# A change to a kernel

A Trainium2 kernel in raw Bass. Each change is traced through the code before it is run; then its result is given, and at the end why.

## The inputs

The reference program's inputs, by name, type and shape:

~~~text
x: float32 [64, 32, 256]
ctx_1024: float32 [64, 257, 256]
mask_BxS2_bf1: bool [64, 257]
L0_xattn_ln_x_g: float32 [256]
L0_xattn_ln_x_b: float32 [256]
L0_xattn_ln_l_g: float32 [256]
L0_xattn_ln_l_b: float32 [256]
L0_xattn_qn_g: float32 [64]
L0_xattn_kn_g: float32 [64]
L0_xattn_Wq: float32 [256, 1024]
L0_xattn_Wkv: float32 [256, 2048]
L0_xattn_Wout: float32 [1024, 256]
L0_xattn_bout: float32 [256]
L0_attn_Wq: float32 [256, 256]
L0_attn_Wk: float32 [256, 256]
L0_attn_Wv: float32 [256, 256]
L0_attn_Wo: float32 [256, 256]
L0_attn_qn_w: float32 [16]
L0_attn_kn_w: float32 [16]
L0_ffn_gate_w: float32 [256, 64]
L0_ffn_shared_gate_w: float32 [256, 1]
L0_ffn_shared_gate_up_w: float32 [256, 1024]
L0_ffn_shared_down_w: float32 [512, 256]
L0_ffn_expert_gate_up_w: float32 [64, 256, 256]
L0_ffn_expert_down_w: float32 [64, 128, 256]
L1_xattn_wq: float32 [256, 16, 64]
L1_xattn_wk: float32 [256, 16, 64]
L1_xattn_wv: float32 [256, 16, 64]
L1_xattn_wo: float32 [16, 64, 256]
L1_xattn_bo: float32 [256]
L1_attn_c_attn_w: float32 [768, 256]
L1_attn_c_attn_b: float32 [768]
L1_attn_q2l_w: float32 [32, 16]
L1_attn_q2l_b: float32 [32]
L1_attn_kv2l_w: float32 [32, 16]
L1_attn_kv2l_b: float32 [32]
L1_attn_l2o_w: float32 [16, 32]
L1_attn_l2o_b: float32 [16]
L1_attn_wqk_w: float32 [32, 32]
L1_attn_wqk_b: float32 [32]
L1_attn_cproj_w: float32 [256, 256]
L1_attn_cproj_b: float32 [256]
L1_ffn_weight: float32 [256, 256]
L1_ffn_aux_weight1: float32 [256, 256]
L1_ffn_aux_weight2: float32 [256, 256]
L1_ffn_bias: float32 [256]
~~~

## The kernel

This version passes the check below. Parts that the changes do not touch are left out, as marked.

~~~python
from collections import namedtuple
from contextlib import ExitStack, contextmanager
import numpy as np
import concourse.bass as bass
from concourse import mybir
F32 = mybir.dt.float32
BF16 = mybir.dt.bfloat16
U32 = mybir.dt.uint32
F32R = mybir.dt.float32r
U8 = mybir.dt.uint8
ALU = mybir.AluOpType
ACT = mybir.ActivationFunctionType
AX = mybir.AxisListType
P = 128
B, S, D = 64, 32, 256
NT = B * S // P
BT = P // S
FC = D // P
# ... lines 19 to 25 left out
NG = B // GB
# ... lines 27 to 38 left out
        self.nc, self.dram, self.used = nc, dram, []
        self.all = ctx.enter_context(nc.psum_tensor("banks", [P, 8, 512], F32))
        self.bank = [self.all[:, 2 * i:2 * i + 2, :] for i in range(4)]
        self.X = ctx.enter_context(nc.sbuf_tensor("residual", [P, NT, D], F32))
        self.ident = ctx.enter_context(nc.sbuf_tensor("ident", [P, P], F32))
# ... lines 44 to 54 left out
    def memory(self):
        with ExitStack() as stack:
            yield stack
# ... lines 58 to 60 left out
    def psum(self, i):
        return self.bank[i // 2][:, i % 2, :]
    def buffers(self, stack, **shapes):
        made = {}
        for name, (shape, dtype) in shapes.items():
            made[name] = stack.enter_context(self.nc.sbuf_tensor(f"{name}_{self.nc.next_id()}", shape, dtype))
        return named(made)
    def sems(self, stage, names):
        return named({n: self.semaphore(f"{stage}_{n}") for n in names.split()})
    def several(self, stage, name, count):
        return [self.semaphore(f"{stage}_{name}{i}") for i in range(count)]
# ... lines 72 to 76 left out
def row_stats(nc, dve, rows, stats, mean_var, stats_done, aggr_done, base=0):
# ... lines 78 to 87 left out
    def __init__(self, kit, stage, stack):
        self.kit, self.nc = kit, kit.nc
        self.m = kit.buffers(stack, stats=([P, 6], F32), pair=([P, 2], F32), mv=([P, NT, 2], F32), rstd=([P, NT], F32))
        self.s = kit.sems(f"{stage}_norm", "stats aggr kept eps rstd passed passed_pool")
# ... lines 92 to 99 left out
    def root(self, pool, first, count, calls):
        pool.wait_ge(self.s.kept, first + count)
        part = slice(first, first + count)
        inv_root(self.nc, pool, self.kit.neg_half[:, 0:count], self.m.rstd[:, part], self.m.mv[:, part, 1], 1.0, LN_EPS, ALU.add, self.s.eps, calls + 1, self.s.rstd)
    def ready(self, dve, count=1):
        dve.wait_ge(self.s.rstd, count)
    def rows(self, out, n, rstd=None):
        rstd = self.m.rstd[:, bass.ds(n, 1)] if rstd is None else rstd
        return self.nc.vector.tensor_scalar(out, self.kit.X[:, n, :], self.m.mv[:, n, 0:1], rstd, ALU.subtract, ALU.mult)
# ... lines 109 to 119 left out
def past(engine, sem, value):
    if not isinstance(value, int) or value > 0:
        engine.wait_ge(sem, value)
# ... lines 123 to 128 left out
        self.kit, self.weights = kit, weights
# ... lines 130 to 149 left out
        for at, rows in ((0, d.lat_hi_b[n]), (S, d.lat_lo_b[n]), (2 * S, d.lat_hi_b[n]), (PARTS * S, d.last_parts[n])):
            engine.dma_start(self.m.tails[at:at + rows.shape[0], j % 2, :].bitcast(F32), rows).then_inc(self.stack_in[j % 2], 16)
def keyed_vector(front, dve):
    kit, nc, m, s, wk = front.kit, front.kit.nc, front.m, front.s, front.weights.mk
# ... lines 154 to 192 left out
    kit, nc, m, s, wk = front.kit, front.kit.nc, front.m, front.s, front.weights.mk
# ... lines 194 to 209 left out
    return named(dict(rstd=rstd, key_norms=key_norms, last_key=last_key))
def keyed_scalar(front, act):
    kit, nc, m, s, wk = front.kit, front.kit.nc, front.m, front.s, front.weights.mk
# ... lines 213 to 238 left out
    kit, nc, m, s, wk = front.kit, front.kit.nc, front.m, front.s, front.weights.mk
# ... lines 240 to 297 left out
    return named(dict(rows_T=rows_T, keys=keys, key_sums=key_sums, sums_T=sums_T, norms_T=norms_T, spread=spread))
def latent_queries(kit, cross, front, ahead):
    nc, d = kit.nc, kit.dram
    X = kit.X
# ... lines 302 to 318 left out
        s = kit.sems("lat", "norm_in w_in wk_in last_in valid_in half set ident16 stats aggr eps r1 r1sq var2 r2 r gain cent ln_ready hi lo lnT_ps lnT k_ps k_sq k_copied kss "
                     "q_ps q_sq q_copied qss rq_scaled rq rk_scaled rk qh kh qT_ps qT_low qT_high kT_ps kT last_cent passed lastn last_hi last3 lastT_ps lastT kl_ps kl_sq "
                     "kl_copied kl_ss rkl_scaled rkl klh klT_ps klT masked mask_out last_out sel_in high split")
        x_in = kit.several("lat", "x_in", XP)
        ln_stored, qT_stored, kT_stored = kit.pair("lat", "ln_stored"), kit.pair("lat", "qT_stored"), kit.pair("lat", "kT_stored")
        def past(engine, sem, value):
            if not isinstance(value, int) or value > 0:
                engine.wait_ge(sem, value)
        with nc.Block(no_gpsimd_drain=True) as block:
# ... lines 328 to 330 left out
                def rows(i):
                    part = slice(i * NT // XP, (i + 1) * NT // XP)
                    sp.dma_start(X[:, part, :], x_tiles[:, part, :]).then_inc(x_in[i], 16)
# ... lines 334 to 613 left out
                def rows_T(n, k):
                    act.wait_ge(s.lnT_ps, n + 1)
                    nc.scalar.copy(m.lnT[:, k].rearrange("p f t -> p (f t)"), kit.psum(0)[:, 0:FC * P]).then_inc(s.lnT, 1)
# ... lines 617 to 643 left out
                def last_rows():
                    act.wait_ge(s.lastn, 1)
                    for i in range(2):
                        nc.scalar.copy(m.last3[:, i, :], m.lastn[:]).then_inc(s.last_hi, 1)
                    act.wait_ge(s.lastT_ps, 1)
                    nc.scalar.copy(m.lastT[:], kit.psum(0)[:, 0:FC * B].rearrange("p (f t) -> p f t", f=FC)).then_inc(s.lastT, 1)
# ... lines 650 to 704 left out
                def rows_T(n, k):
                    pe.wait_ge(s.ln_ready, n + 1)
                    past(pe, s.lnT, n)
                    for f in range(FC):
                        mm = nc.tensor.transpose(kit.psum(0)[:, f * P:(f + 1) * P], m.ln[:, k, f * P:(f + 1) * P], kit.ident[:])
                    mm.then_inc(s.lnT_ps, 1)
                def product(lhsT, rows, bank, w, done):
                    for half in range(2):
                        for f in range(FC):
                            mm = nc.tensor.matmul(kit.psum(bank + half)[0:rows, :], lhsT[:, f, :], w[:, f, half * 512:(half + 1) * 512], start=(f == 0), stop=(f == FC - 1))
                    mm.then_inc(done, 1)
# ... lines 716 to 808 left out
class CrossWeights:
    def __init__(self, kit, stack, stage, keyed):
        self.kit, self.keyed = kit, keyed
        self.m = kit.buffers(stack, wv=([P, FC, INNER], F32), wo=([P, NP_, D], F32), bo=([P, D], F32))
        if keyed:
            self.mk = kit.buffers(stack, wk_hi=([P, FC, INNER], F32R), wk_lo=([P, FC, INNER], F32R), sel=([P, 2, P], BF16),
                                  g_x=([P, D], F32), b_x=([P, D], F32), heads=([P, 2, S], F32))
            self.loaded, self.count = kit.semaphore(f"{stage}_loaded"), 16 * 6
        else:
            self.mp = kit.buffers(stack, wkT=([P, NP_, D], F32))
            self.first, self.first_count = kit.semaphore(f"{stage}_first"), 16 * 2
            self.loaded, self.count = kit.semaphore(f"{stage}_loaded"), 16 * 2
# ... lines 821 to 835 left out
def cross_keyed(kit, stage, weights, front, plain, after):
    nc, d = kit.nc, kit.dram
    X, wm, wk = kit.X, weights.m, weights.mk
    RB, QB, KEYS, ROWS, TAIL, NK = front.RB, front.QB, front.KEYS, front.ROWS, front.TAIL, front.NK
# ... lines 840 to 863 left out
        with nc.Block(no_gpsimd_drain=True) as block:
# ... lines 865 to 1189 left out
def cross_plain(kit, stage, kept, weights, plain, norm, turning, after):
    nc, d = kit.nc, kit.dram
    X, wm, wkT = kit.X, weights.m, weights.mp.wkT
    RB, TB = 4, 4
    HALF = HC // 2
    GN = GT // P
    with kit.memory() as st:
# ... lines 1197 to 1219 left out
        def past(engine, sem, value):
            if value > 0:
                engine.wait_ge(sem, value)
# ... lines 1223 to 1227 left out
        with nc.Block(no_gpsimd_drain=True) as block:
            @block.sync
            def _(sp):
                def rows(n):
                    past(sp, s.diff, n - RB + 1)
                    sp.dma_start(m.rows[:, n % RB], d.ctx[n, 0:KF * P, :].rearrange("(c p) d -> p c d", p=P)).then_inc(rows_in[n % RB], 16)
                    sp.dma_start(m.last[:, n % RB, :], d.ctx[n, KF * P:CTX, :].to_broadcast([P, D])).then_inc(rows_in[n % RB], 16)
                    past(sp, s.mix1, n - TB + 1)
                    sp.dma_start(m.rowsT[:, n % TB], d.ctxT[n].rearrange("(f p) k -> p f k", p=P)).then_inc(rowsT_in[n % TB], 16)
# ... lines 1237 to 1247 left out
            def _(dve):
# ... lines 1249 to 1315 left out
                def last(g):
# ... lines 1317 to 1328 left out
                    if g + 1 < NG:
                        for i in range(GN):
                            after.tile(dve, g * GN + i, s.x_add, g * GN + i + 1)
# ... lines 1332 to 1349 left out
            def _(pool):
# ... lines 1351 to 1360 left out
                def bias(g):
                    for i in range(GN):
                        t = g * GN + i
                        pool.wait_ge(s.xl, t + 1)
                        nc.gpsimd.tensor_tensor(X[:, t, :], X[:, t, :], wm.bo[:], ALU.add).then_inc(s.biased, 1)
# ... lines 1366 to 1377 left out
                def ahead(g, j):
# ... lines 1379 to 1414 left out
            def _(act):
                def rows_T(u, tiles):
                    act.wait_ge(s.xlT_ps, u + 1)
                    nc.scalar.copy(m.xlT[:, :, span(tiles)], kit.psum(6).rearrange("p (f t) -> p f t", f=FC)[:, :, span(tiles)]).then_inc(s.xlT, 1)
# ... lines 1419 to 1434 left out
                def mixed(n, j):
                    for f, done in enumerate((s.mix0, s.mix1)):
                        act.wait_ge(s.mix_ps, n * FC + (f + 1))
                        nc.scalar.activation(m.mix[:, f, :, j * S:(j + 1) * S], kit.bank[3][:, f, :].rearrange("p (h q) -> p h q", h=H), ACT.Identity,
                                             bias=m.rowsT[:, n % TB, f, CTX - 1:CTX]).then_inc(done, 1)
# ... lines 1440 to 1463 left out
                def last(g):
# ... lines 1465 to 1483 left out
            def _(pe):
# ... lines 1485 to 1558 left out
                def project(g):
                    pe.wait_ge(s.mix0, (g + 1) * GB)
                    pe.wait_ge(s.mix1, (g + 1) * GB)
                    for i in range(NP_ // 2):
                        if i >= 2:
                            pe.wait_ge(s.o_dve if i % 2 else s.o_act, g * (NP_ // 4) + i // 2)
                        for pr in (2 * i, 2 * i + 1):
                            for half in range(2):
                                h = 2 * pr + half
                                for f in range(FC):
                                    mm = nc.tensor.matmul(spread[half * DH:(half + 1) * DH, i % 2, (pr % 2) * GT:(pr % 2 + 1) * GT],
                                                          wm.wv[:, f, h * DH:(h + 1) * DH], m.mix[:, f, h, :], start=(f == 0), stop=(f == FC - 1),
                                                          skip_group_check=True)
# ... lines 1572 to 1621 left out
class PlainWeights:
    rotary = False
    def __init__(self, kit, stack, later, queries_in):
        self.kit, self.flat = kit, kit.buffers(later, flat=([P, FC * 4 * D], F32)).flat
        gain = kit.buffers(stack, gain=([P, 2, 2], F32)).gain
        cut = FC * 3 * D
        self.m = named({"w": self.flat[:, 0:cut].rearrange("p (f n) -> p f n", f=FC), "wo": self.flat[:, cut:].rearrange("p (f n) -> p f n", f=FC), "gain": gain})
        self.queries, self.queries_in = self.flat[:].rearrange("p (f n) -> p f n", f=FC), queries_in
        self.zeroed, self.loaded, self.count = kit.semaphore("plain_zeroed"), kit.semaphore("plain_loaded"), 16 * (4 + 4 * BT)
    def zero(self, pool):
        self.kit.nc.gpsimd.memset(self.m.gain[:], 0.0).then_inc(self.zeroed, 1)
    def load(self, engine):
# ... lines 1634 to 1644 left out
class RotaryWeights:
    rotary = True
    def __init__(self, kit, stack):
        self.kit = kit
        self.m = kit.buffers(
            stack, wo=([P, FC, D], F32), bo=([P, D], F32), cos=([P, 16], F32), sin=([P, 2, 16], F32), causal=([P, S], F32), wqk=([P, P], F32), wqkb=([P, 1], F32),
            w=([P, FC, QKV], F32), b=([P, QKV], BF16))
        self.zeroed, self.loaded, self.count = kit.semaphore("rotary_zeroed"), kit.semaphore("rotary_loaded"), 16 * (5 + 8)
# ... lines 1653 to 1655 left out
    def load(self, engine):
# ... lines 1657 to 1664 left out
class RotaryProducts:
    def __init__(self, kit, stack, weights):
        self.kit, self.out = kit, weights
        self.m = kit.buffers(
            stack, cw=([P, 6, D], F32), cb=([P, 6], F32), rep=([P, 2, 32], F32), bd=([P, 2, 8, 32], F32), blk=([P, P], F32),
            kvr=([32, 8, 16], F32), lor=([32, 8, 16], F32), kvb=([32, 1], F32), qlb=([P, 32], F32), klb=([P, 32], F32), lob=([P, 16], F32),
            cbb=([P, 6, P], F32), bdv=([P, P], F32), kvbb=([32, P], F32), b=([P, QKV], F32), rest=([P, QKV], F32), high=([P, QKV], BF16), mid=([P, QKV], BF16))
        self.count = 16 * 11
        self.s = kit.sems("rotary_w", "loaded m2_ps bd bdv cbb out_ps out0 out1 ready high rest mid parts")
    def load(self, engine):
# ... lines 1675 to 1683 left out
        nc, kit, m, s, w = self.kit.nc, self.kit, self.m, self.s, self.out.m.w
# ... lines 1685 to 1696 left out
        nc, kit, s, w = self.kit.nc, self.kit, self.s, self.out.m.w
# ... lines 1698 to 1702 left out
        nc, kit, m, s = self.kit.nc, self.kit, self.m, self.s
# ... lines 1704 to 1710 left out
    def high(self, act):
        nc, m, s, bias = self.kit.nc, self.m, self.s, self.out.m.b
# ... lines 1713 to 1716 left out
    def rest(self, dve):
# ... lines 1718 to 1721 left out
    def mid(self, act):
        nc, m, s, bias = self.kit.nc, self.m, self.s, self.out.m.b
# ... lines 1724 to 1726 left out
    def low(self, dve):
        nc, m, s, bias = self.kit.nc, self.m, self.s, self.out.m.b
# ... lines 1729 to 1732 left out
    def products(self, pe):
        nc, kit, m, s = self.kit.nc, self.kit, self.m, self.s
# ... lines 1735 to 1739 left out
        def rows(c):
            return m.bdv[:] if c >= 4 else m.bd[:, c // 2].rearrange("p a b -> p (a b)")
# ... lines 1742 to 1749 left out
        for c in range(6):
            wide = P if c >= 4 else 256
            out = kit.psum(1 + c // 2)[:, (c % 2) * wide:(c % 2 + 1) * wide]
            mm = nc.tensor.matmul(out, m.cbb[:, c, :], rows(c), start=True, stop=(c < 4))
# ... lines 1754 to 1760 stand in the diff
    LS = S ** -0.5
    EV = D // H
    VB = 5
    QK = 1024 if rotary else 512
    WIDTH, PARTS_Q = (2 * H * S, 1) if rotary else (2 * H * 16, 2)
    GN = GT // P
    with kit.stage() as st:
        m = kit.buffers(
            st, xl=([P, 2, D], F32), xlT=([P, 2, FC, P], F32), qk=([P, 2, WIDTH], F32), v=([P, VB, H, S], F32), qkT=([P, 2, WIDTH], F32), qT=([P, 2, H * S], F32),
            score=([P, H, S], F32), top=([P, H], F32), prob=([P, H, S], F32), mass=([P, H], F32), rmass=([P, H], F32), pT=([P, 2, H, S], F32), yT=([P, FC, P], F32))
        if rotary:
            r = kit.buffers(st, one=([P, P], BF16), causal=([P, HC, S], BF16),
                            lat=([P, 2 * H, S], F32), turn=([P, 2 * H, S], F32), qb=([P, 1], F32))
# ... lines 1774 to 1777 left out
        s = kit.sems(stage, "zero one masked gain qb xl xlT_ps xlT qk_ps v_ps sq raw v ss scaled rss lat cosed turned qk qkT qrT_ps qT s_ps "
# ... lines 1779 to 1784 left out
        def past(engine, sem, value):
            if value > 0:
                engine.wait_ge(sem, value)
        def steps(step):
            for n in range(-6, NT + 1):
                step(n, lambda i: 0 <= n + i < NT)
        with nc.Block(no_gpsimd_drain=True) as block:
# ... lines 1792 to 1797 stand in the diff
                def rows(n):
                    past(dve, s.xlT_ps, n - 1)
                    norm.rows(m.xl[:, n % 2, :], n).then_inc(s.xl, 1)
                def key_sums(n):
                    dve.wait_ge(s.sq, n + 1)
                    past(dve, s.rss, n)
                    nc.vector.tensor_reduce(r.ss[:], r.sq[:].rearrange("p (h e) -> p h e", e=16), AX.X, ALU.add).then_inc(s.ss, 1)
                def cosines(n):
                    past(dve, s.qkT, n - 1)
                    for done, i in ((0, 1), (1, 0)):
                        dve.wait_ge(s.qk_ps, n * 2 + i + 1)
                        if done:
                            dve.wait_ge(s.lat, n * 2 + 1)
                        nc.vector.tensor_tensor(m.qk[:, n % 2, i * H * S:(i + 1) * H * S].rearrange("p (h i e) -> p h i e", h=H, e=2),
                                                kit.psum(2 + i).rearrange("p (h i e) -> p h i e", h=H, e=2),
                                                wm.cos[:].unsqueeze(1).unsqueeze(3).to_broadcast([P, H, 16, 2]), ALU.mult).then_inc(s.cosed, 1)
# ... lines 1814 to 1828 left out
                def shifted(n):
                    dve.wait_ge(s.s_ps, n + 1)
                    nc.vector.tensor_reduce(m.top[:].rearrange("p (a c) -> p a c", a=BT), score, AX.X, ALU.max).then_inc(s.top, 1)
                    dve.wait_ge(s.top, n + 1)
                    past(dve, s.p, n)
                    nc.vector.tensor_tensor(m.score[:].rearrange("p (a c) k -> p a c k", a=BT), score,
                                            m.top[:].rearrange("p (a c) -> p a c", a=BT).unsqueeze(3).to_broadcast([P, BT, HC, S]), ALU.subtract).then_inc(s.shift, 1)
                def softmax(n):
                    dve.wait_ge(s.p, n + 1)
                    nc.vector.tensor_reduce(m.mass[:], m.prob[:], AX.X, ALU.add).then_inc(s.mass, 1)
# ... lines 1839 to 1843 left out
                    past(dve, s.y_ps, n - 1)
                    nc.vector.transpose(m.pT[:, n % 2].rearrange("p h q -> p (h q)"), m.prob[:].rearrange("p h k -> p (h k)")).then_inc(s.pT, 1)
                def add(n):
                    dve.wait_ge(s.o_ps, n + 1)
# ... lines 1848 to 1858 stand in the diff
                        add(n - 1)
                    if has(1):
                        softmax(n + 1)
                    if has(6):
                        if n + 6 == NT - GN:
                            norm.ready(dve, NG)
# ... lines 1865 to 1873 left out
                    if n == -2:
                        for t in range(NT - GN, NT):
                            norm.tile(dve, t)
                def constants():
                    dve.wait_ge(weights.loaded, weights.count)
                    if rotary:
                        nc.vector.tensor_scalar(r.qb[:], wm.wqkb[:], LS, None, ALU.mult).then_inc(s.qb, 1)
                        nc.vector.tensor_copy(r.causal[:], wm.causal[:].unsqueeze(1).to_broadcast([P, HC, S])).then_inc(s.masked, 1)
# ... lines 1882 to 1887 stand in the diff
                    if rotary:
                        pool.wait_ge(s.lat, n * 2 + 2)
                        past(pool, s.qk, n)
                        lat, turn = (x[:].rearrange("p h (i e) -> p h i e", e=2) for x in (r.lat, r.turn))
                        for e in range(2):
                            nc.gpsimd.tensor_tensor(turn[:, :, :, e], lat[:, :, :, 1 - e], wm.sin[:, e, :].unsqueeze(1).to_broadcast([P, 2 * H, 16]), ALU.mult).then_inc(s.turned, 1)
# ... lines 1894 to 1897 left out
                def bias(n):
                    pool.wait_ge(s.xl, n + 1)
                    nc.gpsimd.tensor_tensor(X[:, n, :], X[:, n, :], wm.bo[:], ALU.add).then_inc(s.biased, 1)
                def step(n, has):
                    if rotary and has(2):
                        bias(n + 2)
                    if has(4):
                        inner(n + 4)
                    if n == 0:
# ... lines 1907 to 1912 stand in the diff
                pool.wait_ge(s.xl, 2)
# ... lines 1914 to 1919 stand in the diff
                    act.wait_ge(s.xlT_ps, n + 1)
                    past(act, s.qk_ps, (n - 1) * (2 if rotary else 1))
                    nc.scalar.copy(m.xlT[:, n % 2].rearrange("p f t -> p (f t)"), kit.psum(0)[:, 0:D]).then_inc(s.xlT, 1)
                def inner(n):
                    if rotary:
                        past(act, s.turned, n * 2)
                        for i in range(2):
                            act.wait_ge(s.qk_ps, n * 2 + i + 1)
                            if i == 1:
                                act.wait_ge(s.cosed, n * 2 + 1)
                            nc.scalar.copy(r.lat[:, i * H:(i + 1) * H, :], kit.psum(2 + i).rearrange("p (h l) -> p h l", h=H)).then_inc(s.lat, 1)
# ... lines 1931 to 1945 left out
                def queries(n):
# ... lines 1947 to 1952 left out
                    else:
                        act.wait_ge(s.qkT, n + 1)
                        for half in range(2):
                            nc.scalar.activation(m.qT[:, n % 2, half * D:(half + 1) * D], m.qkT[:, n % 2, 0:D], ACT.Identity, scale=r.gain[:, half:half + 1]).then_inc(s.qT, 1)
# ... lines 1957 to 1960 left out
                def mix_T(n):
                    act.wait_ge(s.y_ps, n + 1)
                    past(act, s.o_ps, n)
                    nc.scalar.copy(m.yT[:].rearrange("p f (b q) -> p b f q", b=BT), mixed).then_inc(s.yT, 1)
                def step(n, has):
                    if not rotary and has(2):
                        queries(n + 2)
                    if has(1):
                        exps(n + 1)
                    if has(5):
# ... lines 1971 to 1976 stand in the diff
                        mix_T(n)
                    if rotary and has(4):
# ... lines 1979 to 1989 stand in the diff
                    pe.wait_ge(s.xl, n + 1)
                    past(pe, s.xlT, n)
                    for f in range(FC):
                        mm = nc.tensor.transpose(kit.psum(0)[:, f * P:(f + 1) * P], m.xl[:, n % 2, f * P:(f + 1) * P], kit.ident[:])
                    mm.then_inc(s.xlT_ps, 1)
                def product(out, n, columns, bias):
                    if rotary:
                        nc.tensor.matmul(out, r.one[:], wm.b[:, columns], start=True, stop=False)
                    for f in range(FC):
                        mm = nc.tensor.matmul(out, m.xlT[:, n % 2, f, :], w[:, f, columns], start=(f == 0 and not rotary), stop=(f == FC - 1))
                    return mm
                def values(n):
                    pe.wait_ge(s.xlT, n + 1)
# ... lines 2003 to 2048 left out
                def mix(n, more):
# ... lines 2050 to 2059 left out
                    mm.then_inc(s.y_ps, 1)
                def output(n):
# ... lines 2062 to 2065 left out
                    for f in range(FC):
                        mm = nc.tensor.matmul(kit.psum(1)[:, 0:D], m.yT[:, f, :], wm.wo[:, f, :], start=(f == 0), stop=(f == FC - 1))
                    mm.then_inc(s.o_ps, 1)
                def step(n, has):
                    if has(1):
                        scores(n + 1)
                    if has(5):
# ... lines 2073 to 2078 stand in the diff
                        values(n + 4)
                    if has(0):
                        mix(n, has(1))
                    if rotary and has(4):
# ... lines 2083 to 2088 stand in the diff
                        extra.second_product(pe)
                if rotary:
# ... lines 2091 to 2096 stand in the diff
        self.m = kit.buffers(stack, wT=([P, FC, D], F32), a1T=([P, FC, D], F32), a2=([P, FC, D], F32), b=([P, D], F32), a12=([P, FC, D], F32), w=([P, FC, D], F32))
        self.loaded, self.count = kit.semaphore("map_loaded"), 64
        self.a12_ps, self.a12, self.w_ps, self.w = (kit.semaphore(f"map_{n}") for n in ("a12_ps", "a12", "w_ps", "w"))
        self.bank = [kit.psum(6), kit.psum(7)]
    def load(self, engine):
        m, d = self.m, self.kit.dram
# ... lines 2103 to 2105 left out
    def product(self, lhsT, rhs, bank, done):
        for i in range(FC):
            for f in range(FC):
                mm = self.kit.nc.tensor.matmul(bank[:, i * D:(i + 1) * D], lhsT[:, f, i * P:(i + 1) * P], rhs[:, f, :], start=(f == 0), stop=(f == FC - 1))
        mm.then_inc(done, 1)
    def first_product(self, pe):
        pe.wait_ge(self.loaded, self.count)
        self.product(self.m.a1T, self.m.a2, self.bank[0], self.a12_ps)
    def second_product(self, pe):
        pe.wait_ge(self.a12, 1)
        self.product(self.m.wT, self.m.a12, self.bank[1], self.w_ps)
    def first_copy(self, act):
        act.wait_ge(self.a12_ps, 1)
        self.kit.nc.scalar.copy(self.m.a12[:], self.bank[0].rearrange("p (f n) -> p f n", f=FC)).then_inc(self.a12, 1)
# ... lines 2120 to 2201 stand in the diff
GS = 512
EB, OB = 7, 8
class MixtureWeights:
    def __init__(self, kit, stack):
        self.kit = kit
        self.m = kit.buffers(stack, wg=([P, FC, E_ + 1], F32), sgu=([P, FC, 2 * IS], F32), sd=([P, IS // P, D], F32), before=([P, P], F32),
                             rank=([P, NT], F32), first=([P, E_], F32), anti=([P, P], F32))
        self.loaded, self.count = kit.semaphore("moe_loaded"), 112
    def load(self, engine):
        m, d = self.m, self.kit.dram
# ... lines 2212 to 2215 left out
class ExpertWeights:
    def __init__(self, kit, stack):
        self.kit = kit
        m = kit.buffers(stack, wgu=([P, E_ // 2, FC, 2 * I_], F32), wd=([I_, E_ // 2, D], F32))
        self.wgu, self.wd = m
        self.loaded, self.count = kit.semaphore("experts_early"), 2 * 16 * (E_ // 2)
# ... lines 2222 to 2225 left out
class RoutedRows:
    def __init__(self, kit, stack):
        self.kit = kit
        self.m = kit.buffers(stack, flat=([P, EB * ROUTED], F32))
        self.rows = self.m.flat[:].rearrange("p (b c) -> p b c", b=EB)
        self.rows_in = kit.several("exp", "rows_in", EB)
# ... lines 2232 to 2240 left out
def route(kit, weights, norm, kept, early, routed):
    nc, d = kit.nc, kit.dram
    X = kit.X
    GN, GT_, ROUNDS = NT // 4, 4, CAP // 8
    HALF = GN // 2
    SN, RT = IS // P, 8
    RING = {use: i for i, use in enumerate(
        [("rows", 0, 0), ("rows", 0, 1), ("rows", 1, 0), ("rows", 1, 1), ("rows", 2, 0), ("rows", 2, 1), ("keys", 0), ("rows", 3, 0), ("rows", 3, 1), ("keys", 1), ("keys", 2), ("keys", 3)])}
    with kit.stage() as st:
        wm = weights.m
        m = kit.buffers(
            st, ones=([P, P], BF16), before=([P, P], BF16), xlT=([P, FC, B * S], F32), logit=([P, NT, E_ + 1], F32), best=([P, NT, TOPK], F32),
            rest=([P, GT_, E_], F32), chosen=([P, NT, E_], BF16), keep=([P, GT_, E_], F32), place=([P, GT_, E_], F32), far=([P, E_], F32), spot=([P, GT_, TOPK], F32),
# ... lines 2254 to 2257 left out
        stored = kit.several("moe", "stored", RT)
        share = m.logit[:, :, 0:E_]
        rows_ = routed.m.flat[:, 0:RT * D].rearrange("p (t d) -> p t d", t=RT)
        with nc.Block(no_gpsimd_drain=True) as block:
            @block.sync
            def _(sp):
# ... lines 2264 to 2274 left out
            def _(dve):
                def group(g):
                    return slice(GT_ * g, GT_ * g + GT_)
                def rows(first, count):
                    if first >= RT:
                        dve.wait_ge(s.ring_ps, RING["rows", (first + count - RT) // GT_ - 1, 1] + 1)
                    for n in range(first, first + count):
                        if n >= RT:
                            dve.wait_ge(stored[n % RT], 16 * (n // RT))
                        norm.rows(rows_[:, n % RT, :], n).then_inc(s.xl, 1)
# ... lines 2285 to 2337 left out
                norm.tile(dve, NT - 1)
# ... lines 2339 to 2401 left out
            def _(pool):
# ... lines 2403 to 2419 left out
            def _(act):
                def rows_T(g, half):
                    use, n = RING["rows", g, half], GT_ * g + 2 * half
                    act.wait_ge(s.ring_ps, use + 1)
                    nc.scalar.copy(m.xlT[:, :, n * P:(n + 2) * P], kit.psum(use % 2).rearrange("p (f t) -> p f t", f=FC)).then_inc(s.ring, 1)
# ... lines 2425 to 2467 left out
            def _(pe):
# ... lines 2469 to 2579 left out
def experts(kit, kept, weights, routed, plain):
    nc, d = kit.nc, kit.dram
    TURN = E_ // 2
    with kit.memory() as st:
        m = kit.buffers(
            st, rowsT=([P, 2, FC, CAP], F32), silu=([I_, 2, CAP], F32), hidT=([I_, 2, CAP], F32),
            out=([CAP, OB, D], F32), zero=([2, D], F32))
        s = kit.sems("exp", "zero zero_out rT_ps rT gu_ps silu hid y_ps out")
        rows, rows_in, stored = routed.rows, routed.rows_in, kit.several("exp", "stored", OB)
# ... lines 2589 to 2591 left out
        with nc.Block(no_gpsimd_drain=True) as block:
            @block.sync
            def _(sp):
# ... lines 2595 to 2608 left out
            def _(pool):
                for e in range(EB, E_):
                    pool.wait_ge(s.out, e - EB + 1)
                    routed.fetch(kept, e)
            @block.vector
            def _(dve):
# ... lines 2615 to 2631 left out
            def _(act):
                def rows_T(e):
                    act.wait_ge(s.rT_ps, e + 1)
                    if e >= 2:
                        act.wait_ge(s.gu_ps, e - 1)
                    nc.scalar.copy(m.rowsT[:, e % 2].rearrange("p f t -> p (f t)"), kit.psum(e % 2)[:, 0:FC * CAP]).then_inc(s.rT, 1)
# ... lines 2638 to 2651 left out
            def _(pe):
                def rows_T(e):
                    pe.wait_ge(rows_in[e % EB], 16 * (e // EB + 1))
                    if e >= 2:
                        pe.wait_ge(s.rT, e - 1)
                    for f in range(FC):
                        mm = nc.tensor.transpose(kit.psum(e % 2)[:, f * CAP:(f + 1) * CAP], rows[:, e % EB, f * P:(f + 1) * P], kit.ident[:])
                    mm.then_inc(s.rT_ps, 1)
# ... lines 2660 to 2686 left out
def build(nc, dram):
    d = dram
    with ExitStack() as ctx:
        kit = Kit(nc, ctx, dram)
        with kit.stage() as outer:
            norms = named({stage: Norm(kit, stage, outer) for stage in ("sa0", "moe", "lq1", "sa1", "map")})
            queries_in = kit.semaphore("queries_in")
            kept = kit.buffers(outer, token=([CAP, E_], U32), address=([P, NT, TOPK], U32))
            with kit.stage() as st:
                plain = PlainWeights(kit, st, outer, queries_in)
                with kit.stage() as inner:
# ... lines 2698 to 2700 left out
                    latent_queries(kit, cross, front, lambda engine: cross.load(engine, d.Wkv[:, INNER:2 * INNER], d.Wout, d.bout))
                    cross_keyed(kit, "xa0", cross, front, plain, norms.sa0)
                mix = MixtureWeights(kit, st)
                self_attention(kit, "sa0", plain, norms.sa0, mix.load, None, norms.moe)
                mixture(kit, kept, mix, norms.moe, plain)
            with kit.stage() as st:
                turning = RotaryWeights(kit, st)
# ... lines 2708 to 2716 stand in the diff
    a = {k: np.asarray(v) for k, v in inputs.items()}
    x0, s0, f0, x1, s1, f1 = (f"L{i}_{n}_" for i in range(2) for n in ("xattn", "attn", "ffn"))
    row = np.arange(P)
    freq = np.outer(row % S, 1.0 / 10000.0 ** (np.arange(0, 32, 2, dtype=np.float32) / np.float32(32))).astype(np.float32)
    constants = {
        "ident": np.eye(P), "sel": (row[:, None, None] % DH < 24) & (row[:, None, None] % 8 == BT * np.arange(2)[None, :, None] + row[None, None, :] // S),
        "heads": np.arange(S)[None, None, :] == 2 * np.arange(2)[None, :, None] + row[:, None, None] // DH,
        "cos": np.cos(freq), "sin": np.stack([-np.sin(freq), np.sin(freq)], 1),
# ... lines 2725 to 2749 left out
    handles["out_tiles"] = out.rearrange("(t p) d -> t p d", p=P)
    for i in ("hi", "lo"):
        lat = nc.dram_tensor(f"scratch_lat_{i}", (B * S, D), F32, kind="Internal").ap()
# ... lines 2753 to 2758 left out
    handles["routed"] = nc.dram_tensor("scratch_routed", (B * S, ROUTED), F32, kind="Internal").ap()
# ... lines 2760 to 2765 left out
~~~

## The check

Each version is built for the chip and then run in the instruction-level simulator with its race detector on. The run must end, and the outputs must be finite and agree with the reference within bounds. A version can fail by a data race, a semaphore race, a deadlock, NaN or inf, wrong values, a read of memory that it has not written, or a refusal by the build. The simulator fills memory that was never written with NaN and refuses most reads of bytes that still belong to an earlier tile.

## Change 1, to the kernel above

~~~diff
--- before.py
+++ after.py
@@ -1754,7 +1754,7 @@
             if c >= 4:
                 mm = nc.tensor.matmul(out, m.kvbb[:], m.lor[:].rearrange("p a b -> p (a b)"), start=False, stop=True)
         mm.then_inc(s.out_ps, 1)
-def self_attention(kit, stage, weights, norm, ahead, extra, after):
+def self_attention(kit, stage, weights, norm, ahead, extra, after, last=None):
     nc = kit.nc
     X = kit.X
     rotary, wm = weights.rotary, weights.m
@@ -1792,6 +1792,8 @@
             @block.sync
             def _(sp):
                 ahead(sp)
+                if last is not None:
+                    last.store(sp)
             @block.vector
             def _(dve):
                 norm.ready(dve, NG - 1)
@@ -1848,11 +1850,13 @@
                     if rotary:
                         dve.wait_ge(s.biased, n + 1)
                     nc.vector.tensor_tensor(X[:, n, :], X[:, n, :], kit.psum(1)[:, 0:D], ALU.add).then_inc(s.x_add, 1)
-                    if n + 1 < NT:
+                    if n + 1 < NT or last is not None:
                         after.tile(dve, n, s.x_add, n + 1)
                 def step(n, has):
                     if n == -4:
                         constants()
+                    if last is not None and n == NT:
+                        last.last_rows(dve, NT - 2)
                     if has(1):
                         shifted(n + 1)
                     if has(-1):
@@ -1882,6 +1886,10 @@
                     else:
                         nc.vector.scalar_tensor_tensor(r.gain[:], wm.gain[:, 0], 16 ** -0.5, wm.gain[:, 1], ALU.mult, ALU.mult).then_inc(s.gain, 1)
                 steps(step)
+                if last is not None:
+                    last.last_rows(dve, NT - 1)
+                    last.last_total(dve, last.last - 2)
+                    last.last_total(dve, last.last - 1)
             @block.gpsimd
             def _(pool):
                 def inner(n):
@@ -1907,6 +1915,16 @@
                         norm.root(pool, NT - GN, GN, NG - 1)
                     if has(-2) and n % GN == 1:
                         after.root(pool, n - 3, GN, (n - 3) // GN)
+                        if last is not None:
+                            last.rows(pool, n - 3)
+                            last.rows(pool, n - 2)
+                    if last is not None:
+                        if n == 1:
+                            last.bias(pool)
+                        if n == NT:
+                            after.root(pool, NT - 2, 1, NG - 1)
+                        if NT - 4 < n < NT:
+                            last.total(pool, n - NT + 3)
                 if rotary:
                     nc.gpsimd.memset(r.one[:], 1.0).then_inc(s.one, 1)
                     pool.wait_ge(weights.loaded, weights.count)
@@ -1914,6 +1932,12 @@
                 nc.gpsimd.memset(m.v[:, 0], 0.0).then_inc(s.zero, 1)
                 nc.gpsimd.memset(m.v[:, 1:VB], 0.0).then_inc(s.zero, 1)
                 steps(step)
+                if last is not None:
+                    last.total(pool, 3)
+                    last.total(pool, 4)
+                    after.root(pool, NT - 1, 1, NG)
+                    last.total(pool, 5)
+                    last.total(pool, 6)
             @block.scalar
             def _(act):
                 def rows_T(n):
@@ -1971,6 +1995,11 @@
                         rows_T(n + 5)
                     if rotary and has(2):
                         queries(n + 2)
+                    if last is not None and NT - 5 < n < NT:
+                        last.copy(act, n - NT + 5)
+                    if last is not None and n == NT - 1:
+                        last.tanh(act, 3)
+                        last.copy(act, 5)
                     if not rotary and has(4):
                         values(n + 4)
                     if has(0):
@@ -1979,11 +2008,23 @@
                         values(n + 4)
                     if has(4):
                         inner(n + 4)
+                    if last is not None and n == NT - 5:
+                        last.copy(act, 0)
+                    if last is not None and NT - 5 < n < NT:
+                        last.tanh(act, n - NT + 4 if n < NT - 1 else 4)
                     if extra is not None and n == -4:
                         extra.first_copy(act)
                     if extra is not None and n == -3:
                         extra.second_copy(act)
                 steps(step)
+                if last is not None:
+                    last.copy(act, 6)
+                    last.tanh(act, 5)
+                    last.copy(act, 7)
+                    last.tanh(act, 6)
+                    last.copy(act, 8)
+                    last.tanh(act, 7)
+                    last.tanh(act, 8)
             @block.tensor
             def _(pe):
                 def rows_T(n):
@@ -2073,6 +2114,11 @@
                         rows_T(n + 5)
                     if has(-1):
                         output(n - 1)
+                    if last is not None and NT - 5 < n < NT:
+                        last.rows_T(pe, n - NT + 5)
+                    if last is not None and n == NT - 1:
+                        last.product(pe, r.one[:], 3)
+                        last.rows_T(pe, 5)
                     if rotary and has(2):
                         latent_T(n + 2, has(3))
                     if not rotary and has(4):
@@ -2083,6 +2129,16 @@
                         values(n + 4)
                     if has(4):
                         project(n + 4)
+                    if last is not None and n == NT - 5:
+                        pe.wait_ge(s.xlT, NT)
+                        last.rows_T(pe, 0)
+                    if last is not None and NT - 5 < n < NT:
+                        if n == NT - 4:
+                            pe.wait_ge(s.cosed, 2 * NT)
+                            pe.wait_ge(s.lat, 2 * NT)
+                        if n == NT - 2:
+                            pe.wait_ge(s.qT, NT)
+                        last.product(pe, r.one[:], n - NT + 4 if n < NT - 1 else 4)
                     if extra is not None and n == -4:
                         extra.first_product(pe)
                     if extra is not None and n == -3:
@@ -2091,6 +2147,14 @@
                     pe.wait_ge(s.one, 1)
                 pe.wait_ge(weights.loaded, weights.count)
                 steps(step)
+                if last is not None:
+                    last.rows_T(pe, 6)
+                    last.product(pe, r.one[:], 5)
+                    last.rows_T(pe, 7)
+                    last.product(pe, r.one[:], 6)
+                    last.rows_T(pe, 8)
+                    last.product(pe, r.one[:], 7)
+                    last.product(pe, r.one[:], 8)
 class MapWeights:
     def __init__(self, kit, stack):
         self.kit = kit
@@ -2120,82 +2184,102 @@
     def second_copy(self, act):
         act.wait_ge(self.w_ps, 1)
         self.kit.nc.scalar.copy(self.m.w[:], self.bank[1].rearrange("p (f n) -> p f n", f=FC)).then_inc(self.w, 1)
-def tanh_map(kit, weights, norm):
-    nc, d = kit.nc, kit.dram
-    X = kit.X
-    TB, AHEAD = 4, 3
-    with kit.memory() as st:
-        wm = weights.m
-        m = kit.buffers(st, xl=([P, TB, D], F32), xlT=([P, TB, FC, P], F32), h=([P, TB, D], F32), y=([P, TB, D], F32), out=([P, TB, D], F32))
-        s = kit.sems("map", "xl xlT_ps xlT h_ps h y out")
-        stored = kit.several("map", "stored", TB)
-        def past(engine, sem, value):
-            if value > 0:
-                engine.wait_ge(sem, value)
-        with nc.Block(no_gpsimd_drain=True) as block:
-            @block.sync
-            def _(sp):
-                for n in range(NT):
-                    sp.wait_ge(s.out, n + 1)
-                    sp.dma_start(d.out_tiles[n], m.out[:, n % TB, :]).then_inc(stored[n % TB], 16)
-                for k in range(TB):
-                    sp.wait_ge(stored[k], 16 * (NT // TB))
-            @block.vector
-            def _(dve):
-                def rows(n):
-                    past(dve, s.xlT_ps, n - TB + 1)
-                    norm.rows(m.xl[:, n % TB, :], n).then_inc(s.xl, 1)
-                norm.ready(dve, NG - 1)
-                for n in range(TB):
-                    rows(n)
-                norm.tile(dve, NT - 1)
-                for n in range(NT):
-                    dve.wait_ge(s.h_ps, n + 1)
-                    past(dve, s.y, n - TB + 1)
-                    nc.vector.tensor_tensor(m.h[:, n % TB, :], kit.psum(4 + n % TB)[:, 0:D], wm.b[:], ALU.add).then_inc(s.h, 1)
-                    if n + TB == NT - 2:
-                        norm.ready(dve, NG)
-                    if n + TB < NT:
-                        rows(n + TB)
-            @block.gpsimd
-            def _(pool):
-                norm.root(pool, NT - 2, 2, NG - 1)
-                for n in range(NT):
-                    pool.wait_ge(s.y, n + 1)
-                    past(pool, stored[n % TB], 16 * (n // TB))
-                    nc.gpsimd.tensor_tensor(m.out[:, n % TB, :], X[:, n, :], m.y[:, n % TB, :], ALU.add).then_inc(s.out, 1)
-            @block.scalar
-            def _(act):
-                def rows_T(n):
-                    act.wait_ge(s.xlT_ps, n + 1)
-                    past(act, s.h_ps, n - TB + 1)
-                    nc.scalar.copy(m.xlT[:, n % TB].rearrange("p f t -> p (f t)"), kit.psum(n % TB)[:, 0:D]).then_inc(s.xlT, 1)
-                for n in range(AHEAD):
-                    rows_T(n)
-                for n in range(NT):
-                    if n + AHEAD < NT:
-                        rows_T(n + AHEAD)
-                    act.wait_ge(s.h, n + 1)
-                    past(act, s.out, n - TB + 1)
-                    nc.scalar.activation(m.y[:, n % TB, :], m.h[:, n % TB, :], ACT.Tanh).then_inc(s.y, 1)
-            @block.tensor
-            def _(pe):
-                def rows_T(n):
-                    pe.wait_ge(s.xl, n + 1)
-                    past(pe, s.xlT, n - TB + 1)
-                    for f in range(FC):
-                        mm = nc.tensor.transpose(kit.psum(n % TB)[:, f * P:(f + 1) * P], m.xl[:, n % TB, f * P:(f + 1) * P], kit.ident[:])
-                    mm.then_inc(s.xlT_ps, 1)
-                for n in range(AHEAD):
-                    rows_T(n)
-                for n in range(NT):
-                    pe.wait_ge(s.xlT, n + 1)
-                    past(pe, s.h, n - TB + 1)
-                    for f in range(FC):
-                        mm = nc.tensor.matmul(kit.psum(4 + n % TB)[:, 0:D], m.xlT[:, n % TB, f, :], wm.w[:, f, :], start=(f == 0), stop=(f == FC - 1))
-                    mm.then_inc(s.h_ps, 1)
-                    if n + AHEAD < NT:
-                        rows_T(n + AHEAD)
+class TanhMap:
+    UNITS = [(2 * u, 2) for u in range(NT // 2 - 1)] + [(NT - 2, 1), (NT - 1, 1)]
+    def __init__(self, kit, stack, weights, norm):
+        self.kit, self.weights, self.norm = kit, weights, norm
+        self.m = kit.buffers(
+            stack, xl=([P, NT, D], F32), xlT=([P, NT, FC, P], F32), y=([P, NT, D], F32), out=([P, NT, D], F32),
+            b=([P, 2 * D], BF16), high=([P, D], BF16), rest=([P, D], F32), mid=([P, D], BF16))
+        self.s = kit.sems("map", "b xl xl14 xl15 xlT_ps xlT y_ps y out out_dve stored")
+        self.last = len(self.UNITS)
+    def bank(self, u):
+        return self.kit.psum(3 if u < 2 else 2 + u % 2)
+    def bias(self, pool):
+        nc, m, s, w = self.kit.nc, self.m, self.s, self.weights
+        half = [slice(0, D), slice(D, 2 * D)]
+        pool.wait_ge(w.loaded, w.count)
+        nc.gpsimd.memset(m.b[:], 0.0).then_inc(s.b, 1)
+        pool.wait_ge(s.b, 1)
+        nc.gpsimd.tensor_copy(m.high[:], w.m.b[:]).then_inc(s.b, 1)
+        pool.wait_ge(s.b, 2)
+        nc.gpsimd.tensor_copy(m.b[0:1, half[0]], w.m.b[0:1, :]).then_inc(s.b, 1)
+        pool.wait_ge(s.b, 3)
+        nc.gpsimd.tensor_copy(m.b[0:1, half[1]], w.m.b[0:1, :]).then_inc(s.b, 1)
+        pool.wait_ge(s.b, 4)
+        nc.gpsimd.tensor_tensor(m.rest[:], w.m.b[:], m.high[:], ALU.subtract).then_inc(s.b, 1)
+        pool.wait_ge(s.b, 5)
+        nc.gpsimd.tensor_copy(m.b[32:33, half[0]], m.rest[32:33, :]).then_inc(s.b, 1)
+        pool.wait_ge(s.b, 6)
+        nc.gpsimd.tensor_copy(m.b[32:33, half[1]], m.rest[32:33, :]).then_inc(s.b, 1)
+        pool.wait_ge(s.b, 7)
+        nc.gpsimd.tensor_copy(m.mid[:], m.rest[:]).then_inc(s.b, 1)
+        pool.wait_ge(s.b, 8)
+        nc.gpsimd.tensor_tensor(m.b[64:65, half[0]], m.rest[64:65, :], m.mid[64:65, :], ALU.subtract).then_inc(s.b, 1)
+        pool.wait_ge(s.b, 9)
+        nc.gpsimd.tensor_tensor(m.b[64:65, half[1]], m.rest[64:65, :], m.mid[64:65, :], ALU.subtract).then_inc(s.b, 1)
+    def rows(self, pool, n):
+        m, norm = self.m, self.norm
+        norm.ready(pool, n // 2 + 1)
+        self.kit.nc.gpsimd.tensor_scalar(m.xl[:, n, :], self.kit.X[:, n, :], norm.m.mv[:, n, 0:1], norm.m.rstd[:, n:n + 1], ALU.subtract, ALU.mult).then_inc(self.s.xl, 1)
+    def last_rows(self, dve, n):
+        self.norm.ready(dve, n - NT // 2 + 2)
+        self.norm.rows(self.m.xl[:, n, :], n).then_inc(self.s.xl14 if n == NT - 2 else self.s.xl15, 1)
+    def rows_T(self, pe, u):
+        m, s, (t, count) = self.m, self.s, self.UNITS[u]
+        if t == NT - 2:
+            pe.wait_ge(s.xl14, 1)
+        elif t == NT - 1:
+            pe.wait_ge(s.xl15, 1)
+        else:
+            pe.wait_ge(s.xl, t + 2)
+        if u > 0:
+            pe.wait_ge(s.xlT, u)
+        for i in range(count):
+            for f in range(FC):
+                mm = self.kit.nc.tensor.transpose(self.kit.psum(0)[:, i * D + f * P:i * D + (f + 1) * P], m.xl[:, t + i, f * P:(f + 1) * P], self.kit.ident[:])
+        mm.then_inc(s.xlT_ps, 1)
+    def copy(self, act, u):
+        m, s, (t, count) = self.m, self.s, self.UNITS[u]
+        act.wait_ge(s.xlT_ps, u + 1)
+        self.kit.nc.scalar.copy(m.xlT[:, t:t + count].rearrange("p t f x -> p (t f x)"), self.kit.psum(0)[:, 0:count * D]).then_inc(s.xlT, 1)
+    def product(self, pe, one, u):
+        nc, m, s, w, (t, count) = self.kit.nc, self.m, self.s, self.weights, self.UNITS[u]
+        pe.wait_ge(s.xlT, u + 1)
+        if u == 0:
+            pe.wait_ge(s.b, 10)
+            pe.wait_ge(w.w, 1)
+        if u == 1:
+            pe.wait_ge(s.y, 1)
+        if u > 2:
+            pe.wait_ge(s.y, u - 1)
+        nc.tensor.matmul(self.bank(u)[:, 0:count * D], one, m.b[:, 0:count * D], start=True, stop=False, skip_group_check=True)
+        for i in range(count):
+            for f in range(FC):
+                mm = nc.tensor.matmul(self.bank(u)[:, i * D:(i + 1) * D], m.xlT[:, t + i, f, :], w.m.w[:, f, :], start=False, stop=(f == FC - 1), skip_group_check=True)
+        mm.then_inc(s.y_ps, 1)
+    def tanh(self, act, u):
+        m, s, (t, count) = self.m, self.s, self.UNITS[u]
+        act.wait_ge(s.y_ps, u + 1)
+        self.kit.nc.scalar.activation(m.y[:, t:t + count, :].rearrange("p t n -> p (t n)"), self.bank(u)[:, 0:count * D], ACT.Tanh).then_inc(s.y, 1)
+    def total(self, pool, u):
+        m, s, (t, count) = self.m, self.s, self.UNITS[u]
+        pool.wait_ge(s.y, u + 1)
+        self.kit.nc.gpsimd.tensor_tensor(m.out[:, t:t + count, :], self.kit.X[:, t:t + count, :], m.y[:, t:t + count, :], ALU.add).then_inc(s.out, 1)
+    def last_total(self, dve, u):
+        m, s, (t, count) = self.m, self.s, self.UNITS[u]
+        dve.wait_ge(s.y, u + 1)
+        self.kit.nc.vector.tensor_tensor(m.out[:, t, :], self.kit.X[:, t, :], m.y[:, t, :], ALU.add).then_inc(s.out_dve, 1)
+    def store(self, sp):
+        m, s = self.m, self.s
+        for u, (t, count) in enumerate(self.UNITS):
+            if count == 2:
+                sp.wait_ge(s.out, u + 1)
+            else:
+                sp.wait_ge(s.out_dve, t - NT + 3)
+            for i in range(count):
+                sp.dma_start(self.kit.dram.out_tiles[t + i], m.out[:, t + i, :]).then_inc(s.stored, 16)
+        sp.wait_ge(s.stored, 16 * NT)
 E_, TOPK, CAP = 64, 8, 128
 I_, IS = 128, 512
 ROUTED = D + E_
@@ -2708,9 +2792,8 @@
                 with kit.stage() as inner:
                     cross = CrossWeights(kit, inner, "xa1", False)
                     cross_plain(kit, "xa1", kept, cross, plain, norms.lq1, turning, norms.sa1)
-                last = MapWeights(kit, st)
-                self_attention(kit, "sa1", turning, norms.sa1, last.load, last, norms.map)
-                tanh_map(kit, last, norms.map)
+                mapped = MapWeights(kit, st)
+                self_attention(kit, "sa1", turning, norms.sa1, mapped.load, mapped, norms.map, TanhMap(kit, st, mapped, norms.map))
 def kernel(**inputs):
     import concourse.bacc as bacc
     from concourse.bass_utils import run_bass_kernel_spmd
~~~

### Trace

1. Hunks. (a) `self_attention` gains `last`. (b) SP calls `last.store`. (c) DVE `add` now runs `after.tile` for tile 15; `last_rows(14)` at step 16; `last_rows(15)` and `last_total` 7, 8 after the loop. (d) Pool gains `last.rows`, `last.bias`, roots for tiles 14 and 15, and `total` 0..6. (e) ACT gains `copy` and `tanh` 0..8. (f) PE gains `rows_T` and `product` 0..8, with waits on `s.xlT`, `cosed`, `lat`, `qT`. (g) `tanh_map` is replaced by `TanhMap`: buffers `xl xlT y out b high rest mid`, PSUM banks 0, 2, 3, new `map_*` semaphores. (h) `build` wires it in.

2. Constants. NT = 16, FC = 2, D = 256. `after.root(pool, n - 3, GN, (n - 3) // GN)` with `n % GN == 1` and `has(-2)` roots tiles n-3 and n-2, so GN = 2 and n = 3, 5, ..., 15. That roots tiles 0..13 in calls 0..6, and the old `root(pool, NT - 2, 2, NG - 1)` was call 7, so NG = 8. UNITS are (0,2)..(12,2), (14,1), (15,1), with u = 0..8 and `last.last` = 9.

3. Norm counts. `rows` at n = 3 waits `rstd >= 1` for tiles 0 and 1; at n = 15 it waits 7 for tiles 12 and 13, after call 6. The root for tile 14 (calls 7) gives 8, and `last_rows(14)` waits 14-8+2 = 8. Tile 15 (calls 8) gives 9, and the wait is 9. `root` waits `kept >= 15`, from `add(14)` in DVE step 15, and `kept >= 16`, from `add(15)` in step 16. `ready` calls `dve.wait_ge` on the engine passed in, here Pool. The bodies of `tile` and `inv_root` are left out. The counts agree.

4. Is X ordered for Pool `rows`? `X[:, n]` is last written by DVE `add`. `after.tile` waits `x_add`, root waits `kept`, and `rows` waits `rstd`, so the chain holds for X, `mv` and `rstd`. `total(u)` waits `s.y >= u+1`, which lies downstream of the same chain. `last_total` on DVE reads X tiles 14 and 15 behind `s.y`, which descends from `xl14` and `xl15`.

5. Bias chain. There are ten increments: memset 1, high 2, two copies 4, rest 5, two copies 7, mid 8, two subtracts 10. `product(0)` waits 10, and every Pool instruction waits for the one before it, as the Trainium skill page "GPSIMD Engine Reference" requires where one reads partitions that a different Q7 core wrote in the one before. Operands start at partitions 0, 32, 64, with both inputs on the same partition, all in SBUF. `m.b` is fully zeroed before the matmul with ones sums over 128 partitions, giving high + mid + low. `w.m.b` is [P, D], and the old code read all of it, so rows 32 and 64 are loaded. `loaded >= 64` guards the read.

6. Order of use. ACT runs copy0 (end of step 11), copy1, tanh0 (12), copy2, tanh1 (13), copy3, tanh2 (14), copy4, tanh3, copy5, tanh4 (15), then copy6, tanh5, copy7, tanh6, copy8, tanh7, tanh8. PE runs T0 (11), T1, P0 (12), T2, P1 (13), T3, P2 (14), T4, P3, T5, P4 (15), then T6, P5, T7, P6, T8, P7, P8. Both count in ascending u, so `xlT_ps`, `xlT`, `y_ps` and `y` each have one producer and match their waits.

7. Bank 0. The attention's last `rows_T(15)` runs at step 10. T0 waits the attention's `s.xlT >= 16`, so ACT's last copy is complete. T(u) waits map `xlT >= u`, and copy(u) waits `xlT_ps >= u+1`. Two tiles fill columns 0..511, exactly one bank. Other uses of `psum(0)` in this block are not among the printed lines.

8. Banks 2 and 3. `bank(u)` gives 3, 3, 2, 3, 2, 3, 2, 3, 2. P1 waits `y >= 1` (tanh0). P3 waits `y >= 2` (tanh1, bank 3). P4 waits 3 (tanh2, bank 2), and P8 waits 7 (tanh6, bank 2). Each rewrite follows its reader. Before P0, PE waits `cosed >= 32` and `lat >= 32`, which covers both readers of `psum(2 + i)` for tile 15, whose `project` ran at step 11. Does the bank see later attention use? `latent_T(n + 2)` runs through step 13, and its body is left out. P2, the first map use of bank 2, comes at step 14 after `qT >= NT`. `queries(15)` is on ACT at step 13. The rotary branch of `queries` is left out, so whether it increments once per tile and reads bank 2 cannot be seen. P0 and P1 keep to bank 3 during steps 12 and 13.

9. Accumulation. The bias matmul with `start=True` covers all 128 partitions and `count * D` columns. By the Trainium skill page "PSUM — Partial Sum Buffer", it clears the bank's bits and sets them on those columns, so the `start=False` matmuls add. Matmuls complete in program order, so the increment on the last `mm` is sound. The bf16 ones with bf16 bias form matches operand dtypes.

10. Deadlock, middle steps. T0 needs `xl >= 2`, from Pool step 3. T5 needs 12, from Pool step 13, and T6 needs 14, from Pool step 15. Pool `total(0)` at step 13 needs tanh0, at the end of ACT step 12, which needs P0 at PE step 12. `total(2)` at step 15 comes after `rows(12)` and `rows(13)` and needs tanh2 from step 14. Pool `bias(15)` is at step 13, before `total(0)`. Nothing at PE step 14 or earlier needs Pool beyond step 13's root and rows, and T3 needs only `xl >= 8`. `last.bias` at Pool step 1 waits only on the DMA issued by `ahead(sp)`.

11. Deadlock, tail. DVE step 16 first waits `rstd >= 8`. Pool step 16 needs `kept >= 15` from DVE step 15, where `add(14)` needs `output(14)` at PE step 15, issued before T4. That step's `shifted(16)` and `softmax(16)` are absent. PE step 15 then runs P3 (copy3, tanh1), T5 (copy4), `mix(15)`, P4 (tanh2), and ACT runs copy4, tanh3, copy5, `mix_T(15)`, tanh4 in a compatible order. PE step 16 runs `output(15)` before T6. Pool then runs `total(3)`, `total(4)`, root 15, and the two totals need only step-15 work. T7 needs `xl14` and T8 needs `xl15`, after P6, and neither depends on later PE work. `total(5)` and `total(6)` follow. No cycle forms.

12. Stores. Unit u <= 6 waits `out >= u+1`. Tile 14 waits `out_dve >= 1` and tile 15 waits 2. `stored` is waited only at 256, the full count of 16 DMAs, so no partial value is used. `xl`, `xlT`, `y` and `out` have one slot per tile, so the removed ring waits need no replacement.

13. Space. The new buffers take 4 × 16384 + 1024 + 512 + 1024 + 512 = 68608 bytes per partition, now live beside the attention buffers. X is 16 KiB, the printed attention buffers about 45 KiB, the map weights 11 KiB, and `flat` 8 KiB. The rotary weights depend on QKV, whose definition is left out, so the total cannot be formed. The printed part sits well under 208 KiB. Do the new bytes overlap the freed cross-stage buffers unsafely? They are first written inside this block, after the earlier block has ended.

14. Weighing. No printed line gives a fault: counts match, banks are handed over by waits, and no wait cycle appears. The riskiest new access is P2's write into bank 2 at step 14, closed by `pe.wait_ge(s.qT, NT)`, with P0 into bank 3 next, closed by the `cosed` and `lat` waits. The residual risk lies in the unprinted bank use of `latent_T` and `queries`, and in space. The forecast is a pass.

Verdict before the run: it passes the check (chance of passing: 70 in 100).

### Result

The version failed with a data race.

~~~text
RaceCondition: Serialization hazard (Pool instruction with Q7 core 0 reading SBUF partitions 64-79 then Pool instruction with Q7 core 4 reading SBUF partitions 64-79): the earlier instruction is Pool instruction #1586 and engine Pool is only synchronized with Pool instructions through #1585 when the current instruction issues; two Q7 cores both reading, or both writing, the same 16 SBUF partitions at the same time can corrupt data and hang the Pool engine (seen on trn2 hardware). Make the Pool engine wait for the earlier instruction's completion before it issues the current one.
Earlier instruction:
I-38806 :  PL TensorTensor wait:S[map_b]>=9 out=[dt.bfloat16@b_38048_set+33024:[[512, 1], [1, 256]]] in=[dt.float32@rest_38050_set+16384:[[256, 1], [1, 256]], dt.bfloat16@mid_38051_set+16384:[[256, 1], [1, 256]]] op=AluOpType.subtract  update:S[map_b]++1
Current instruction:
I-38808 :  PL TensorTensor wait:S[sa1_xl]>=5 out=[dt.float32@residual_set+1024:[[4096, 128], [1, 256]]] in=[dt.float32@residual_set+1024:[[4096, 128], [1, 256]], dt.float32@bo_29658_set:[[256, 128], [1, 256]]] op=AluOpType.add  update:S[sa1_biased]++1
~~~

## Trying a fix

The earlier instruction waits for `map_b` at 9 and writes at offset 33024 = 64 * 512 + 256: it is the tenth in `TanhMap.bias`, the subtract into `m.b[64:65, half[1]]`. Its operands start at partition 64, so Q7 core 0 reads partitions 64-79. The current one waits for `sa1_xl` at 5: it is `bias(4)` of Pool step 2, over all partitions, where core 4 reads 64-79. The added `last.bias(pool)` ends step 1, and nothing on Pool waits for the tenth increment; only PE does, in `product`. Pool is therefore synchronized through #1585, not #1586. Step 5 of the trace looked between the ten instructions, not behind the last. A repair can wait for 10 before any later Pool instruction. The end of `bias` serves every caller; no other printed Pool instruction starts off partition 0.

~~~diff
--- before.py
+++ after.py
@@ -2219,4 +2219,5 @@
         pool.wait_ge(s.b, 9)
         nc.gpsimd.tensor_tensor(m.b[64:65, half[1]], m.rest[64:65, :], m.mid[64:65, :], ALU.subtract).then_inc(s.b, 1)
+        pool.wait_ge(s.b, 10)
     def rows(self, pool, n):
         m, norm = self.m, self.norm
~~~

The wait for 10 stands behind the tenth increment and before `bias(4)`, so Pool is synchronized through #1586 there. It depends only on Pool's own earlier instructions, so it adds no cycle, and it changes no count, no space and not PE's wait for 10. What remains is a fault later in the run that this stop hid, most likely in bank use by left-out bodies such as `latent_T` and `queries`, or in the tail. Chance of passing: 80 in 100.

The patched version passed the check.

The run confirms that the wait clears the reported race and that no other fault shows; the patched version was not run on a chip. It cures the fault: Pool waits for the tenth instruction, giving up only its overlap with the next one. "no other printed Pool instruction starts off partition 0" is false: the copies into `m.b[32:33, ...]` and the first subtract into `m.b[64:65, half[0]]` do, each already followed by a Pool wait.

## Why change 1 failed

The deciding rule comes from the message: two Q7 cores may not both read, or both write, one group of 16 partitions at the same time, even with no bytes in common. The add into X also stands in the passing kernel, where its printed Pool neighbours span all 128 partitions, so each group stays with one core. The message reports corruption and hangs on trn2; a chip was not run.

The trace in hindsight. Step 5 went wrong: "every Pool instruction waits for the one before it" holds for instructions two to ten of `bias`. The step closed the tenth with "`product(0)` waits 10", a PE wait, and never looked at what Pool issues next. It noted that operands start at "partitions 0, 32, 64", but did not ask which core serves a one-partition operand. The page it cited says that consecutive Pool instructions are no barrier between cores.

Step 14's "No printed line gives a fault" is therefore false, and its riskiest access, bank 2, is unchanged in the patched version. The semaphore counts and bank orders of steps 3, 6, 8, 10 and 12 recount correctly where the lines are printed, as does 68608 in step 13. Step 13's "about 45 KiB" is too low: the 512 columns of `kit.psum(2 + i)` split into `H` groups of `S` give H = 16, and the printed `m` and `r` buffers of the rotary stage then come to about 52 KiB, which still leaves the printed part well under 208 KiB.

To carry over. When a change adds Pool instructions whose operands start above partition 0, such as `[64:65]`, find the Q7 core that serves each group of 16 partitions, counted from the operand's start partition. Where two Pool instructions, in either order, both read or both write one group through different cores, check that Pool waits for the earlier one's completion before it issues the later one, even when the two share no bytes. A wait by another engine on the chain's final count does not by itself order them.
